# A change to a kernel

A Trainium2 kernel in raw Bass. Each change is traced through the code before it is run; then its result is given, and at the end why.

## The inputs

From the reference program:

~~~python
kernel_name = 'mk_hybrid_d1_jaxref_r8_39ab5f'
~~~

The reference program's inputs, by name, type and shape:

~~~text
L0_attn_a_content: float32 [4, 1024, 128]
L0_attn_a_Wq: float32 [128, 128]
L0_attn_a_Wk: float32 [128, 128]
L0_attn_a_Wv: float32 [128, 128]
L0_attn_b_w_qkv: float32 [384, 128]
L0_attn_b_w_out: float32 [128, 128]
L0_attn_b_b_out: float32 [128]
L0_ffn_router_w: float32 [128, 8]
L0_ffn_expert_bias: float32 [8]
L0_ffn_w1: float32 [8, 128, 128]
L0_ffn_w2: float32 [8, 128, 128]
L0_ffn_w3: float32 [8, 128, 128]
L0_ffn_sw1: float32 [128, 128]
L0_ffn_sw2: float32 [128, 128]
L0_ffn_sw3: float32 [128, 128]
~~~

## The kernel

This version passes the check below. Parts that the changes do not touch are left out, as marked.

~~~python
from contextlib import ExitStack
import numpy as np
import concourse.bass as bass
from concourse import mybir
F32 = mybir.dt.float32
BF16 = mybir.dt.bfloat16
ALU = mybir.AluOpType
ACT = mybir.ActivationFunctionType
AX = mybir.AxisListType
P = 128
B = 4
S = 1024
D = 128
HD = 8
NG = 4
GH = 4
GR = GH * HD
NT = S // P
TILES = B * NT
CHUNK = 512
CT = CHUNK // P
CHUNKS = B * S // CHUNK
HALVES = S // CHUNK
E = 8
NE = E + 1
PARTS = 3
PR = 32
MAXROW = PARTS * PR
VW = (HD + 1) * GH
EPS = 1e-5
SCALE = float(HD) ** -0.5
DMA = 16
class Buffers:
    pass
def allocate(nc, ctx):
    m = Buffers()
    def sb(name, shape, dt=F32):
        return ctx.enter_context(nc.sbuf_tensor(name, shape, dt))
    m.x = sb("x", [P, TILES * D])
    m.attn = sb("attn", [P, TILES * D])
    m.ident = sb("ident", [P, P])
    m.w_q = sb("w_q", [P, 2, 2, D])
# ... lines 43 to 46 left out
    m.w_router = sb("w_router", [P, E])
    m.e_bias = sb("e_bias", [P, E])
    m.w1 = sb("w1", [P, NE, D])
    m.w2 = sb("w2", [P, NE, D])
    m.w3 = sb("w3", [P, NE, D])
    m.gates = sb("gates", [P, TILES, NE])
    m.xn = sb("xn", [P, 2, CHUNK])
    m.xt = sb("xt", [P, 2, CHUNK])
    m.stats = sb("stats", [P, 2, CT, 6])
    m.mv_chunk = sb("mv_chunk", [P, 2, CT * 2])
    m.mv = sb("mv", [P, TILES * 2])
    m.rstd = sb("rstd", [P, TILES])
    m.expo = sb("expo", [P, TILES])
    m.qx = sb("qx", [P, NG, GH, S], BF16)
    m.kx = sb("kx", [P, NG, GH, S], BF16)
    m.probs = sb("probs", [P, 4, GH, S])
    m.room = m.probs[:, :, :, :].rearrange("p a h s -> p (a h s)")
    m.vg = sb("vg", [P, NG, NT, VW])
    m.causal = sb("causal", [P, P])
    m.w01 = sb("w01", [P, HD + 1])
    m.ps_one = ctx.enter_context(nc.psum_tensor("ps_one", [P, 2, CHUNK], F32))
    m.ps_two = ctx.enter_context(nc.psum_tensor("ps_two", [P, 2, 2 * CHUNK], F32))
    m.ps_sum = ctx.enter_context(nc.psum_tensor("ps_sum", [P, 2, CHUNK], F32))
    m.q_parts = nc.dram_tensor("q_parts", (B, PARTS, P, S), BF16, kind="Internal").ap()
    m.k_parts = nc.dram_tensor("k_parts", (B, PARTS, P, S), BF16, kind="Internal").ap()
    m.v_rows = nc.dram_tensor("v_rows", (B, NG, NT, P, GR), F32, kind="Internal").ap()
    return m
def tile_cols(tile):
    return bass.ds(tile * D, D)
def chunk_cols(chunk):
    return bass.ds(chunk * CHUNK, CHUNK)
def hold(eng, sem, value, passed):
    eng.wait_ge(sem, value)
    eng.sem_inc(passed, 1)
def over_chunks(eng, body, lead=0, start=0):
    pairs = (CHUNKS - lead - start) // 2
    def run(t, low, high):
        body(t, low, lambda k: low + k >= 0 and high + k < CHUNKS)
    for t in range(-lead, start):
        run(t, t, t)
    with eng.Fori(0, pairs) as i:
        for h in range(2):
            run(i * 2 + (start + h), start + h, start + h + 2 * pairs - 2)
    for t in range(start + 2 * pairs, CHUNKS):
        run(t, t, t)
def moments(dve, m, s, chunk, h):
    hold(dve, s.stats_kept, chunk, s.passed)
    for t in range(CT):
        dve.bn_stats(m.stats[:, h, t, :], m.x[:, tile_cols(chunk * CT + t)]).then_inc(s.moments, 1)
    hold(dve, s.moments, chunk * CT + CT, s.passed)
    for t in range(CT):
        dve.bn_aggr(m.mv_chunk[:, h, t * 2:t * 2 + 2], m.stats[:, h, t, :]).then_inc(s.stats_done, 1)
    hold(dve, s.stats_done, chunk * CT + CT, s.passed)
    dve.tensor_copy(m.mv[:, bass.ds(chunk * (CT * 2), CT * 2)], m.mv_chunk[:, h, :]).then_inc(s.stats_kept, 1)
def setup(nc, m, a):
    with ExitStack() as ctx:
        x_loaded = [ctx.enter_context(nc.semaphore(f"x_loaded{b}")) for b in range(B)]
        loaded = ctx.enter_context(nc.semaphore("loaded"))
        cleared = ctx.enter_context(nc.semaphore("cleared"))
        zeroed = ctx.enter_context(nc.semaphore("zeroed"))
        s = moment_semaphores(nc, ctx, "s")
        block = ctx.enter_context(nc.Block())
        loads = [
            (m.w_q[:, 0, 0, :], a["a_wq"]),
            (m.w_q[:, 1, 0, :], a["a_wk"]),
            (m.w_v[:, :], a["a_wv"]),
        ]
        @block.sync
        def _(sp):
            for b in range(B):
                sp.dma_start(m.x[:, b * NT * D:(b + 1) * NT * D].rearrange("p (t d) -> p t d", d=D),
                             a["x"][b, :, :].rearrange("(t p) d -> p t d", p=P)).then_inc(x_loaded[b], DMA)
            for out, src in loads:
                sp.dma_start(out, src).then_inc(loaded, DMA)
            sp.wait_ge(loaded, DMA * len(loads))
        @block.gpsimd
        def _(pool):
            pool.memset(m.kx[:, :, :, :].bitcast(F32), 0.0).then_inc(zeroed, 1)
            pool.memset(m.ident[:, :], 0.0).then_inc(cleared, 1)
            pool.memset(m.w01[:, :], 0.0).then_inc(cleared, 1)
            pool.memset(m.causal[:, :], 1.0).then_inc(cleared, 1)
            pool.memset(m.expo[:, :], -0.5)
            pool.memset(m.vg[:, :, :, GR:VW], 1.0)
            pool.memset(m.gates[:, :, E:NE], 1.0)
            pool.wait_ge(cleared, 3)
            pool.affine_select(out=m.causal[:, :], in_=m.causal[:, :], compare_op=ALU.is_ge, fill=0.0,
                               base=0, pattern=[[1, P]], channel_multiplier=-1)
            pool.affine_select(out=m.ident[:, :], in_=m.ident[:, :], compare_op=ALU.not_equal, fill=1.0,
                               base=0, pattern=[[-1, P]], channel_multiplier=1)
            pool.memset(m.w01[:, HD:HD + 1], 1.0)
        @block.vector
        def _(dve):
            dve.memset(m.qx[:, :, :, :].bitcast(F32), 0.0)
            dve.memset(m.ps_sum[:, :, :], 0.0)
            for chunk in range(CHUNKS):
                dve.wait_ge(x_loaded[chunk // HALVES], DMA)
                moments(dve, m, s, chunk, chunk % 2)
            dve.wait_ge(zeroed, 1)
            dve.memset(m.kx[MAXROW:MAXROW + PARTS, :, :, :], 1.0)
def moment_semaphores(nc, ctx, tag):
    def sem(name):
        return ctx.enter_context(nc.semaphore(f"{tag}_{name}"))
    s = Buffers()
    s.moments = sem("moments")
    s.stats_done = sem("stats_done")
    s.stats_kept = sem("stats_kept")
    s.passed = sem("passed_moments")
    return s
def norm_semaphores(nc, ctx, tag):
    def sem(name):
        return ctx.enter_context(nc.semaphore(f"{tag}_{name}"))
    s = Buffers()
    s.shifted = sem("shifted")
    s.rstd_done = sem("rstd_done")
    s.xn_done = sem("xn_done")
    s.turned = sem("turned")
    s.xt_done = sem("xt_done")
    return s
def norm_pool_rstd(pool, m, s):
    pool.tensor_scalar(m.rstd[:, :], m.mv[:, 1:2 * TILES:2], EPS, 0.0, ALU.add, ALU.add).then_inc(s.shifted, 1)
    pool.wait_ge(s.shifted, 1)
    pool.tensor_tensor(m.rstd[:, :], m.rstd[:, :], m.expo[:, :], ALU.pow).then_inc(s.rstd_done, 1)
def norm_dve_apply(dve, m, s, chunk, low):
    if low <= 0:
        dve.wait_ge(s.rstd_done, 1)
    if low >= 2:
        dve.wait_ge(s.turned, chunk - 1)
    for t in range(CT):
        tile = chunk * CT + t
        dve.tensor_scalar(m.xn[:, low % 2, t * P:(t + 1) * P], m.x[:, tile_cols(tile)],
                          m.mv[:, bass.ds(tile * 2, 1)], m.rstd[:, bass.ds(tile, 1)],
                          ALU.subtract, ALU.mult).then_inc(s.xn_done, 1)
def norm_pe_turn(pe, m, s, chunk, low):
    h = low % 2
    pe.wait_ge(s.xn_done, chunk * CT + CT)
    if low >= 2:
        pe.wait_ge(s.xt_done, chunk - 1)
    for t in range(CT):
        last = pe.transpose(m.ps_one[:, h, t * P:(t + 1) * P], m.xn[:, h, t * P:(t + 1) * P], m.ident[:, :])
    last.then_inc(s.turned, 1)
LOADS = 2 * PARTS * PARTS + 1
def load_group(sp, m, b, g, group_loaded):
    for p in range(PARTS):
        for c in range(PARTS):
            r = p * PR + c * HD
            for dst, src, part in ((m.qx, m.q_parts, p), (m.kx, m.k_parts, c)):
                rows = src[bass.ds(b, 1), part, g * GR:(g + 1) * GR, :]
                sp.dma_start(dst[r:r + HD, g, :, :].rearrange("p h s -> p (h s)"),
                             rows.rearrange("b (d h) s -> (b d) (h s)", h=GH)).then_inc(group_loaded[g], DMA)
    sp.dma_start(m.vg[:, g, :, 0:GR],
                 m.v_rows[bass.ds(b, 1), g, :, :, :].rearrange("b t p r -> p (b t) r")
                 ).then_inc(group_loaded[g], DMA)
def project(nc, m, layer, weights, later, group_loaded):
    rope = layer == "b"
    with ExitStack() as ctx:
        def sem(name):
            return ctx.enter_context(nc.semaphore(f"{layer}p_{name}"))
        s = norm_semaphores(nc, ctx, f"{layer}p")
        w_loaded = sem("w_loaded")
        later_loaded = sem("later_loaded")
# ... lines 207 to 214 left out
        low_done = sem("low_done")
        stored = [sem(f"stored{h}") for h in range(2)]
        staging_free = sem("staging_free")
        room = m.room
        prod = room[:, 0:4096].rearrange("p (h k n) -> p h k n", h=2, k=2)
        rest = room[:, 4096:6144].rearrange("p (h n) -> p h n", h=2)
        vbuf = room[:, 6144:7168].rearrange("p (h n) -> p h n", h=2)
        pbuf = room[:, 7168:10240].bitcast(BF16).rearrange("p (h c n) -> p h c n", h=2, c=PARTS)
        USES = 2 if rope else 1
        def source(h):
            return prod[:, h, 0, :] if rope else m.ps_two[:, h, :]
        block = ctx.enter_context(nc.Block())
        @block.sync
        def _(sp):
            for out, src in weights:
                sp.dma_start(out, src).then_inc(w_loaded, DMA)
            for out, src in later:
                sp.dma_start(out, src).then_inc(later_loaded, DMA)
            sp.sem_inc(staging_free, 2)
            def store(b, h):
                chunk = b * 2 + h
                sp.wait_ge(v_copied, chunk + 1)
                for t in range(CT):
                    out = m.v_rows[bass.ds(b, 1), :, h * CT + t, :, :].rearrange("b g p r -> p (b g) r")
                    sp.dma_start(out, vbuf[:, h, t * D:(t + 1) * D].rearrange("p (g r) -> p g r", g=NG)
                                 ).then_inc(stored[h], DMA)
                for c, part_done in enumerate((high, middle, low_done)):
                    sp.wait_ge(part_done, chunk + 1)
                    for i, dst in enumerate((m.q_parts, m.k_parts)):
                        out = dst[bass.ds(b, 1), c, :, h * CHUNK:(h + 1) * CHUNK].rearrange("b p n -> (b p) n")
                        sp.dma_start(out, pbuf[:, h, c, i * CHUNK:(i + 1) * CHUNK]).then_inc(stored[h], DMA)
                sp.wait_ge(stored[h], (b + 1) * (DMA * (2 * PARTS + CT)))
                sp.sem_inc(staging_free, 1)
            for b in range(2):
                for h in range(2):
                    store(b, h)
            for g in range(3):
                load_group(sp, m, 0, g, group_loaded)
            with sp.Fori(0, B - 2) as b:
                for h in range(2):
                    store(b + 2, h)
            if later:
                sp.wait_ge(later_loaded, DMA * len(later))
        @block.gpsimd
        def _(pool):
            norm_pool_rstd(pool, m, s)
            def body(t, low, has):
                if rope and has(2):
                    chunk, h = t + 2, low % 2
                    pool.wait_ge(product, chunk * 2 + 2)
                    pool.tensor_tensor(prod[:, h, 0, :], prod[:, h, 0, :], prod[:, h, 1, :], ALU.add
                                       ).then_inc(rotated, 1)
                if has(0):
                    h = low % 2
                    pool.wait_ge(middle, t + 1)
                    pool.tensor_tensor(pbuf[:, h, 2, :], rest[:, h, :], pbuf[:, h, 1, :], ALU.subtract
                                       ).then_inc(low_done, 1)
            over_chunks(pool, body, lead=2)
        @block.vector
        def _(dve):
            def body(t, low, has):
                if has(3):
                    norm_dve_apply(dve, m, s, t + 3, low + 3)
                if rope and has(1):
                    chunk, h = t + 1, (low + 1) % 2
                    if low + 1 <= 0:
                        dve.wait_ge(w_loaded, DMA * len(weights))
                    if low + 1 >= 2:
                        dve.wait_ge(rest1, chunk - 1)
                    for n in range(2):
                        dve.wait_ge(qk_done, chunk * 2 + n + 1)
                        half = low + 1 & 1
                        table = m.rope[:, n, half * CHUNK:(half + 1) * CHUNK].unsqueeze(1).to_broadcast([P, 2, CHUNK])
                        dve.tensor_tensor(prod[:, h, n, :].rearrange("p (i n) -> p i n", i=2),
                                          m.ps_two[:, n, :].rearrange("p (i n) -> p i n", i=2), table,
                                          ALU.mult).then_inc(product, 1)
                if has(0):
                    h = low % 2
                    dve.wait_ge(high, t + 1)
                    if low >= 2:
                        dve.wait_ge(low_done, t - 1)
                    dve.tensor_tensor(rest[:, h, :], source(h), pbuf[:, h, 0, :], ALU.subtract).then_inc(rest1, 1)
            over_chunks(dve, body, lead=3, start=2)
        @block.scalar
        def _(act):
            def body(t, low, has):
                if has(3):
                    h = (low + 3) % 2
                    act.wait_ge(s.turned, t + 4)
                    act.activation(m.xt[:, h, :], m.ps_one[:, h, :], ACT.Copy).then_inc(s.xt_done, 1)
                if has(1):
                    chunk, h = t + 1, (low + 1) % 2
                    act.wait_ge(staging_free, chunk + 1)
                    act.wait_ge(v_done, chunk + 1)
                    act.activation(vbuf[:, h, :], m.ps_sum[:, h, :], ACT.Copy).then_inc(v_copied, 1)
                    if rope:
                        act.wait_ge(rotated, chunk + 1)
                    else:
                        act.wait_ge(qk_done, chunk + 1)
                    act.activation(pbuf[:, h, 0, :], source(h), ACT.Copy).then_inc(high, 1)
                if has(0):
                    h = low % 2
                    act.wait_ge(rest1, t + 1)
                    act.activation(pbuf[:, h, 1, :], rest[:, h, :], ACT.Copy).then_inc(middle, 1)
            over_chunks(act, body, lead=3)
        @block.tensor
        def _(pe):
            def body(t, low, has):
                if has(1):
                    norm_pe_turn(pe, m, s, t + 1, low + 1)
                if has(0):
                    h = low % 2
                    if weights and low <= 0:
                        pe.wait_ge(w_loaded, DMA * len(weights))
                    pe.wait_ge(s.xt_done, t + 1)
                    for n in range(USES):
                        slot = n if rope else h
                        if rope and low >= 1:
                            pe.wait_ge(product, t * 2 + n - 1)
                        if not rope and low >= 2:
                            pe.wait_ge(rest1, t - 1)
                        for i in range(2):
                            last = pe.matmul(m.ps_two[:, slot, i * CHUNK:(i + 1) * CHUNK],
                                             m.w_q[:, i, n, :], m.xt[:, h, :], start=True, stop=True)
                        last.then_inc(qk_done, 1)
                    if low >= 2:
                        pe.wait_ge(v_copied, t - 1)
                    for k in range(CT):
                        last = pe.matmul(m.ps_sum[:, h, k * D:(k + 1) * D], m.xt[:, h, k * P:(k + 1) * P],
                                         m.w_v[:, :], start=True, stop=True, skip_group_check=True)
                    last.then_inc(v_done, 1)
            over_chunks(pe, body, lead=1, start=2)
def attend(nc, m, layer, group_loaded):
# ... lines 348 to 350 left out
    STEPS = NT * GH
    QUARTER = S // 4
    USES = STEPS + 2
    AHEAD = STEPS + 1 + NT
    with ExitStack() as ctx:
        def sem(name):
            return ctx.enter_context(nc.semaphore(f"{layer}t_{name}"))
        def sb(name, shape, dt=F32):
            return ctx.enter_context(nc.sbuf_tensor(f"{layer}t_{name}", shape, dt))
# ... lines 360 to 369 left out
        passed = sem("passed")
        passed_dve = sem("passed_dve")
# ... lines 372 to 379 left out
        block = ctx.enter_context(nc.Block())
# ... lines 381 to 410 left out
        def _(sp):
            def maxima(n, g):
                sp.wait_ge(split, 4 * n + 4)
                for c in range(PARTS):
                    sp.dma_start(m.qx[MAXROW + c:MAXROW + c + 1, g, :, :].rearrange("p h (t q) -> p (h t) q", q=P),
                                 mparts[:, c, :]).then_inc(max_loaded, DMA)
            def body(b, g, n_left, first):
                n = b * NG + g
                if n_left >= 4:
                    if not first:
                        sp.wait_ge(pv_done, STEPS * n)
                    load_group(sp, m, b + (g + 3) // NG, (g + 3) % NG, group_loaded)
                if n_left >= 2:
                    maxima(n + 1, (g + 1) % NG)
            maxima(0, 0)
            over_groups(sp, body)
        @block.gpsimd
        def _(pool):
            def split_max(n, count, first=False):
                hold(pool, two_read, count, passed)
                if not first:
                    hold(pool, max_loaded, DMA * PARTS * n, passed)
                pool.tensor_copy(mparts[:, 0, :], turned_max[:, :]).then_inc(split, 1)
                pool.wait_ge(split, 4 * n + 1)
                pool.tensor_tensor(left[:, :], turned_max[:, :], mparts[:, 0, :], ALU.subtract).then_inc(split, 1)
                hold(pool, split, 4 * n + 2, passed)
                pool.tensor_copy(mparts[:, 1, :], left[:, :]).then_inc(split, 1)
                pool.wait_ge(split, 4 * n + 3)
                pool.tensor_tensor(mparts[:, 2, :], left[:, :], mparts[:, 1, :], ALU.subtract).then_inc(split, 1)
            def body(b, g, n_left, first):
                n = b * NG + g
                for jj, j in enumerate(order):
                    if masked_after:
                        pool.wait_ge(exp_done, (n * STEPS + jj * GH + GH) * 2)
                        if not (first and jj < 2):
                            pool.wait_ge(pv_done, n * STEPS + 4 * (jj - 1))
                        pool.tensor_tensor(pdiag[:, jj % 2, :, :], m.probs[:, jj % 4, :, j * P:(j + 1) * P],
                                           m.causal[:, :].unsqueeze(1).to_broadcast([P, GH, P]),
                                           ALU.mult).then_inc(masked, 1)
                    if jj == 5 and n_left >= 2:
                        done = min(STEPS - NT + 2, scores_beside(n_left)) + (0 if first else 1) + 1
                        split_max(n + 1, uses_before(n, n_left, first) + done)
            split_max(0, STEPS + 1, first=True)
            over_groups(pool, body)
        @block.scalar
        def _(act):
            def copy_sums(n, half):
                act.wait_ge(pv_done, (n + 1) * STEPS - 2 * (1 - half))
                act.activation(sums[:, half * CHUNK:(half + 1) * CHUNK], m.ps_sum[:, half, :],
                               ACT.Copy).then_inc(o_copied, 1)
            def body(b, g, n_left, first):
                n = b * NG + g
                for jj in range(NT):
                    if not (first and jj < 4):
                        act.wait_ge(pv_done, n * STEPS + 4 * (jj - 3))
                    for hh in range(GH):
                        for half in range(2):
                            act.wait_ge(t_filled, (n * STEPS + jj * GH + hh) * 2 + half + 1)
                            act.activation(m.probs[:, jj % 4, hh, half * CHUNK:(half + 1) * CHUNK],
                                           m.ps_one[:, half, :], ACT.Exp, scale=SCALE).then_inc(exp_done, 1)
                        if not first and (jj, hh) in ((0, 2), (1, 0)):
                            copy_sums(n - 1, jj)
            over_groups(act, body)
            for half in range(2):
                copy_sums(n_groups - 1, half)
        @block.vector
        def _(dve):
# ... lines 478 to 486 left out
            def finish(n, b, g, slot, count):
                dve.wait_ge(two_filled, count + 1)
                src = m.ps_two[:, slot, :].rearrange("p (t h r) -> p t h r", t=NT, h=GH)
                dve.reciprocal(recip[:, :, :, :], src[:, :, :, HD:HD + 1]).then_inc(o_step, 1)
                dve.wait_ge(o_step, n * 3 + 1)
                dve.tensor_tensor(heads[:, :, :, :], src[:, :, :, 0:HD],
                                  recip[:, :, :, :].to_broadcast([P, NT, GH, HD]), ALU.mult).then_inc(two_read, 1)
                hold(dve, two_read, count + 1, passed_dve)
                dest = m.x if masked_after else m.attn
# ... lines 496 to 498 left out
                if masked_after:
                    dve.tensor_tensor(cols, cols, flat, ALU.add).then_inc(o_step, 2)
                else:
                    dve.tensor_copy(cols, flat).then_inc(o_step, 2)
            def body(b, g, n_left, first):
                n = b * NG + g
                for k, (_, kind, v) in enumerate(uses(n_left, first)):
                    count, slot = uses_before(n, n_left, first) + k, (slot_of(g, first) + k) % 2
                    if kind == "score":
                        ahead, hh, i = score_step(v)
                        take_max((g + ahead) % 2, hh, i, slot, count)
                    elif kind == "sums":
                        finish(n - 1, *((b, g - 1) if g else (b - 1, NG - 1)), slot, count)
                    else:
                        copy_max(slot, count, n + 1)
# ... lines 514 to 521 left out
        def _(pe):
# ... lines 523 to 542 left out
            def weigh(n, g, jj, quarter, first):
# ... lines 544 to 546 left out
                if quarter == 0:
                    pe.wait_ge(exp_done, (n * STEPS + jj * GH + GH) * 2)
                lo, hi, edge = quarter * QUARTER, (quarter + 1) * QUARTER, (j + 1) * P
                if not masked_after:
# ... lines 551 to 569 left out
            def body(b, g, n_left, first):
                n = b * NG + g
                todo = uses(n_left, first)
                k = 0
                def exponents(jj, hh, half):
                    u = (n * STEPS + jj * GH + hh) * 2 + half
                    if not (first and jj == 0 and hh == 0):
                        pe.wait_ge(exp_done, u - 1)
                    pe.matmul(m.ps_one[:, half, :], m.kx[:, g, hh, order[jj] * P:(order[jj] + 1) * P],
                              m.qx[:, g, hh, half * CHUNK:(half + 1) * CHUNK], start=True, stop=True
                              ).then_inc(t_filled, 1)
                pe.wait_ge(max_loaded, DMA * PARTS * (n + 1))
                for step in range(STEPS):
                    jj, hh = divmod(step, GH)
                    exponents(jj, hh, 0)
                    while k < len(todo) and todo[k][0] == step:
                        _, kind, v = todo[k]
                        count, slot = uses_before(n, n_left, first) + k, (slot_of(g, first) + k) % 2
                        if kind == "score":
                            ahead, sh, i = score_step(v)
                            sg = (g + ahead) % NG
                            if sh == 0 and i == 0:
                                pe.wait_ge(group_loaded[sg], DMA * LOADS * (b + (g + ahead) // NG + 1))
                            slot_free(count)
                            score(sg, sh, i, slot)
                        elif kind == "sums":
                            turn_sums(n - 1, slot, count)
                        else:
                            turn_max((g + 1) % 2, slot, count)
                        k += 1
                    exponents(jj, hh, 1)
                    if jj:
                        weigh(n, g, jj - 1, hh, first)
                    elif not first:
                        weigh(n - 1, (g - 1) % NG, NT - 1, hh, False)
            for v in range(STEPS + NT):
                if v % STEPS == 0:
                    pe.wait_ge(group_loaded[v // STEPS], DMA * LOADS)
                if v == STEPS:
                    turn_max(0, 0, STEPS)
                count = v + v // STEPS
                slot_free(count, first=count < 2)
                score(v // STEPS, v // NT % GH, v % NT, count % 2)
            over_groups(pe, body)
            for quarter in range(4):
                weigh(n_groups - 1, NG - 1, NT - 1, quarter, False)
            turn_sums(n_groups - 1, uses_in_all % 2, uses_in_all)
def project_out(nc, m):
    with ExitStack() as ctx:
        def sem(name):
            return ctx.enter_context(nc.semaphore(f"o_{name}"))
        s = moment_semaphores(nc, ctx, "o")
        passed_pool = sem("passed_pool")
        copied = sem("copied")
        turned = sem("turned")
        at_done = sem("at_done")
        mixed = sem("mixed")
        biased = sem("biased")
        added = sem("added")
        mix = m.room[:, 0:2 * CHUNK].rearrange("p (h n) -> p h n", h=2)
        block = ctx.enter_context(nc.Block())
        @block.scalar
        def _(act):
            def body(t, low, has):
                if has(2):
                    if low + 2 >= 2:
                        act.wait_ge(turned, t + 1)
                    act.activation(m.xn[:, low % 2, :], m.attn[:, chunk_cols(t + 2)], ACT.Copy).then_inc(copied, 1)
                if has(1):
                    h = (low + 1) % 2
                    act.wait_ge(turned, t + 2)
                    act.activation(m.xt[:, h, :], m.ps_one[:, h, :], ACT.Copy).then_inc(at_done, 1)
            over_chunks(act, body, lead=2)
        @block.tensor
        def _(pe):
            def body(t, low, has):
                if has(1):
                    h = (low + 1) % 2
                    pe.wait_ge(copied, t + 2)
                    for k in range(CT):
                        last = pe.transpose(m.ps_one[:, h, k * P:(k + 1) * P], m.xn[:, h, k * P:(k + 1) * P],
                                            m.ident[:, :])
                    last.then_inc(turned, 1)
                if has(0):
                    h = low % 2
                    pe.wait_ge(at_done, t + 1)
                    if low >= 2:
                        pe.wait_ge(biased, t - 1)
                    for k in range(CT):
                        last = pe.matmul(m.ps_two[:, h, k * D:(k + 1) * D], m.xt[:, h, k * P:(k + 1) * P],
                                         m.w_out[:, :], start=True, stop=True, skip_group_check=True)
                    last.then_inc(mixed, 1)
            over_chunks(pe, body, lead=1, start=2)
        @block.gpsimd
        def _(pool):
            def body(t, low, has):
                x = m.x[:, chunk_cols(t)]
                hold(pool, biased, t + 1, passed_pool)
                pool.tensor_tensor(x, x, mix[:, low % 2, :], ALU.add).then_inc(added, 1)
            over_chunks(pool, body)
        @block.vector
        def _(dve):
            def body(t, low, has):
                if has(2):
                    h = low % 2
                    dve.wait_ge(mixed, t + 3)
                    if low >= 0:
                        dve.wait_ge(added, t + 1)
                    bias = m.b_out[:, :].unsqueeze(1).to_broadcast([P, CT, D])
                    dve.tensor_tensor(mix[:, h, :].rearrange("p (t d) -> p t d", t=CT),
                                      m.ps_two[:, h, 0:CHUNK].rearrange("p (t d) -> p t d", t=CT),
                                      bias, ALU.add).then_inc(biased, 1)
                if has(0):
                    hold(dve, added, t + 1, s.passed)
                    moments(dve, m, s, t, low % 2)
            over_chunks(dve, body, lead=2)
def route(nc, m, xt_all, layer):
    with_moments = layer == "a"
    with ExitStack() as ctx:
        def sem(name):
            return ctx.enter_context(nc.semaphore(f"{layer}r_{name}"))
        s = norm_semaphores(nc, ctx, f"{layer}r")
        mom = moment_semaphores(nc, ctx, f"{layer}r") if with_moments else None
        kept = sem("kept")
        scored, taken = sem("scored"), sem("taken")
        step, exped, ranked = sem("step"), sem("exped"), sem("ranked")
        room = m.room[:, B * S:]
        def scratch(n):
            return room[:, n * TILES * E:(n + 1) * TILES * E].rearrange("p (t e) -> p t e", e=E)
        logits, prob, sel, eq, rank, hot, sel2, hot2 = (scratch(n) for n in range(8))
        small = room[:, 8 * TILES * E:8 * TILES * E + 4 * TILES].rearrange("p (k t) -> p k t", k=4)
        block = ctx.enter_context(nc.Block())
        @block.gpsimd
        def _(pool):
            if with_moments:
                pool.wait_ge(mom.stats_kept, CHUNKS)
            norm_pool_rstd(pool, m, s)
            for e in range(E):
                pool.memset(rank[:, :, e:e + 1], float(E - e)).then_inc(ranked, 1)
        @block.scalar
        def _(act):
            def body(t, low, has):
                h = low % 2
                act.wait_ge(s.turned, t + 1)
                if low >= 2:
                    act.wait_ge(scored, t - 1)
                act.activation(m.xt[:, h, :], m.ps_one[:, h, :], ACT.Copy).then_inc(s.xt_done, 1)
                act.activation(xt_all[:, chunk_cols(t)], m.ps_one[:, h, :], ACT.Copy).then_inc(kept, 1)
            over_chunks(act, body, start=2)
            act.wait_ge(step, 2)
            act.activation(prob, prob, ACT.Exp).then_inc(exped, 1)
        @block.tensor
        def _(pe):
            def body(t, low, has):
                if has(1):
                    if low + 1 >= 2:
                        pe.wait_ge(kept, t)
                    norm_pe_turn(pe, m, s, t + 1, low + 1)
                if has(0):
                    h = low % 2
                    pe.wait_ge(s.xt_done, t + 1)
                    if low >= 2:
                        pe.wait_ge(taken, t - 1)
                    for k in range(CT):
                        last = pe.matmul(m.ps_sum[:, h, k * E:(k + 1) * E], m.xt[:, h, k * P:(k + 1) * P],
                                         m.w_router[:, :], start=True, stop=True, skip_group_check=True)
                    last.then_inc(scored, 1)
            over_chunks(pe, body, lead=1, start=2)
        @block.vector
        def _(dve):
            flat = room[:, 0:TILES * E]
            if with_moments:
                over_chunks(dve, lambda t, low, has: moments(dve, m, mom, t, low % 2), start=2)
            def body(t, low, has):
                if has(2):
                    norm_dve_apply(dve, m, s, t + 2, low + 2)
                if has(0):
                    dve.wait_ge(scored, t + 1)
                    dve.tensor_copy(flat[:, bass.ds(t * (CT * E), CT * E)], m.ps_sum[:, low % 2, 0:CT * E]
                                    ).then_inc(taken, 1)
            over_chunks(dve, body, lead=2)
            def wide(k):
                return small[:, k, :].unsqueeze(2).to_broadcast([P, TILES, E])
            done = [0]
            def chain(ins):
                done[0] += 1
                ins.then_inc(step, 1)
                dve.wait_ge(step, done[0])
            dve.wait_ge(taken, CHUNKS)
            chain(dve.tensor_reduce(small[:, 0, :], logits, AX.X, ALU.max))
            chain(dve.tensor_tensor(prob, logits, wide(0), ALU.subtract))
            dve.wait_ge(exped, 1)
            chain(dve.tensor_reduce(small[:, 1, :], prob, AX.X, ALU.add))
            chain(dve.reciprocal(small[:, 1, :], small[:, 1, :]))
            chain(dve.tensor_tensor(prob, prob, wide(1), ALU.mult))
            bias = m.e_bias[:, :].unsqueeze(1).to_broadcast([P, TILES, E])
            chain(dve.tensor_tensor(sel, prob, bias, ALU.add))
            dve.wait_ge(ranked, E)
            for src, out in ((sel, hot), (sel2, hot2)):
                chain(dve.tensor_reduce(small[:, 2, :], src, AX.X, ALU.max))
                chain(dve.tensor_tensor(eq, src, wide(2), ALU.is_equal))
                chain(dve.tensor_tensor(eq, eq, rank, ALU.mult))
                chain(dve.tensor_reduce(small[:, 3, :], eq, AX.X, ALU.max))
                chain(dve.tensor_tensor(out, rank, wide(3), ALU.is_equal))
                if out is hot:
                    chain(dve.scalar_tensor_tensor(sel2, hot, -3.0e38, sel, ALU.mult, ALU.add))
            chain(dve.tensor_tensor(hot, hot, hot2, ALU.add))
            chain(dve.tensor_tensor(m.gates[:, :, 0:E], hot, prob, ALU.mult))
def experts(nc, m, xt_all, layer, out):
    last_layer = out is not None
    with ExitStack() as ctx:
        def sem(name):
            return ctx.enter_context(nc.semaphore(f"{layer}e_{name}"))
# ... lines 783 to 788 left out
        passed = sem("passed")
        put = sem("put")
        s = None if last_layer else moment_semaphores(nc, ctx, f"{layer}e")
        stored = [sem(f"stored{h}") for h in range(2)]
        acc_free = sem("acc_free")
# ... lines 794 to 798 left out
        block = ctx.enter_context(nc.Block())
        gates_flat = m.gates[:, :, :].rearrange("p t e -> p (t e)")
        @block.tensor
        def _(pe):
            def hidden(b, k):
                h, e = divmod(k, NE)
                x1 = xt_all[:, bass.ds((b * 2 + h) * CHUNK, CHUNK)]
                pe.matmul(m.ps_two[:, k % 2, 0:CHUNK], m.w1[:, e, :], x1, start=True, stop=True)
                pe.matmul(m.ps_two[:, k % 2, CHUNK:2 * CHUNK], m.w3[:, e, :], x1, start=True, stop=True
                          ).then_inc(h_done, 1)
            def output(b, k):
                e = k % NE
                pe.wait_ge(a_done, b * (2 * NE) + k + 1)
                if k >= 2:
                    pe.wait_ge(acc_done, (b * (2 * NE) + k - 1) * CT)
                for t in range(CT):
                    last = pe.matmul(m.ps_one[:, k % 2, t * D:(t + 1) * D], hid[:, k % 2, t * P:(t + 1) * P],
                                     m.w2[:, e, :], start=True, stop=True, skip_group_check=True)
                last.then_inc(y_done, 1)
            with pe.Fori(0, B) as b:
                hidden(b, 0)
                for k in range(2 * NE):
                    if k + 1 < 2 * NE:
                        hidden(b, k + 1)
                    output(b, k)
                pe.wait_ge(acc_done, (b + 1) * (2 * NE * CT))
        @block.scalar
        def _(act):
            with act.Fori(0, B) as b:
                for k in range(2 * NE):
                    act.wait_ge(h_done, b * (2 * NE) + k + 1)
                    act.activation(silu[:, k % 2, :], m.ps_two[:, k % 2, 0:CHUNK], ACT.Silu).then_inc(s_done, 1)
        @block.vector
        def _(dve):
            def begin(b, h):
# ... lines 834 to 837 left out
                dve.tensor_copy(gate[:, h, :, :].rearrange("p t e -> p (t e)"),
                                gates_flat[:, bass.ds(chunk * (CT * NE), CT * NE)]).then_inc(begun, 1)
            def gather(b, k):
                h, e = divmod(k, NE)
                before = (b * (2 * NE) + k) * CT
                dve.wait_ge(y_done, b * (2 * NE) + k + 1)
                if e == 0:
                    dve.wait_ge(begun, (b * 2 + h) * 2 + 2)
                else:
                    dve.wait_ge(acc_done, before)
                for t in range(CT):
                    part = acc[:, h, t * D:(t + 1) * D]
                    dve.scalar_tensor_tensor(part, m.ps_one[:, k % 2, t * D:(t + 1) * D], gate[:, h, t, e:e + 1],
                                             part, ALU.mult, ALU.add).then_inc(acc_done, 1)
                if e == NE - 1:
                    hold(dve, acc_done, before + CT, passed)
                    if not last_layer:
                        dve.tensor_copy(m.x[:, chunk_cols(b * 2 + h)], acc[:, h, :]).then_inc(put, 1)
                        dve.wait_ge(put, b * 2 + h + 1)
                        moments(dve, m, s, b * 2 + h, h)
            with dve.Fori(0, B) as b:
                for k in range(2 * NE):
                    if k % NE == 0:
                        begin(b, k // NE)
                    dve.wait_ge(s_done, b * (2 * NE) + k + 1)
                    dve.tensor_tensor(hid[:, k % 2, :], silu[:, k % 2, :], m.ps_two[:, k % 2, CHUNK:2 * CHUNK],
                                      ALU.mult).then_inc(a_done, 1)
                    if k:
                        gather(b, k - 1)
                gather(b, 2 * NE - 1)
        if last_layer:
            @block.sync
            def _(sp):
                sp.sem_inc(acc_free, 2)
                rows = out.rearrange("b (h t p) d -> p b h t d", p=P, t=CT)
                with sp.Fori(0, B) as b:
                    for h in range(2):
                        sp.wait_ge(acc_done, (b * (2 * NE) + (h + 1) * NE) * CT)
                        sp.dma_start(rows[:, bass.ds(b, 1), h, :, :].rearrange("p b t d -> p (b t) d"),
                                     acc[:, h, :].rearrange("p (t d) -> p t d", t=CT)).then_inc(stored[h], DMA)
                        sp.wait_ge(stored[h], DMA * (b + 1))
                        sp.sem_inc(acc_free, 1)
def build(nc, a, out):
    with ExitStack() as ctx:
        m = allocate(nc, ctx)
        xt_all = m.room[:, 0:B * S]
        group_loaded = {layer: [ctx.enter_context(nc.semaphore(f"{layer}_group_loaded{g}")) for g in range(NG)]
# ... lines 885 to 891 left out
        setup(nc, m, a)
        project(nc, m, "a", [], expert_loads, group_loaded["a"])
        attend(nc, m, "a", group_loaded["a"])
        route(nc, m, xt_all, "a")
        experts(nc, m, xt_all, "a", None)
# ... lines 897 to 925 left out
    rows = np.stack([np.concatenate([cos, cos]), np.concatenate([-sin, sin])])
    rows = np.broadcast_to(rows[:, None, :, None, :], (2, NG, 2 * half, GH, S)).reshape(2, P, S)
    return np.ascontiguousarray(rows.transpose(1, 0, 2)).astype(np.float32)
def kernel(**inputs):
# ... lines 930 to 934 left out
    args = {k[3:]: nc.dram_tensor(k, v.shape, F32, kind="ExternalInput").ap() for k, v in arrays.items()}
    out = nc.dram_tensor("out_dram", (B, S, D), F32, kind="ExternalOutput").ap()
# ... lines 937 to 940 left out
~~~

## The check

Each version is built for the chip and then run in the instruction-level simulator with its race detector on. The run must end, and the outputs must be finite and agree with the reference within bounds. A version can fail by a data race, a semaphore race, a deadlock, NaN or inf, wrong values, a read of memory that it has not written, or a refusal by the build. The simulator fills memory that was never written with NaN and refuses most reads of bytes that still belong to an earlier tile.

## Change 1, to the kernel above

~~~diff
--- before.py
+++ after.py
@@ -53,10 +53,11 @@
     m.xn = sb("xn", [P, 2, CHUNK])
     m.xt = sb("xt", [P, 2, CHUNK])
     m.stats = sb("stats", [P, 2, CT, 6])
-    m.mv_chunk = sb("mv_chunk", [P, 2, CT * 2])
-    m.mv = sb("mv", [P, TILES * 2])
+    m.mv = sb("mv", [P, 2, CT, 2])
+    m.shifted = sb("shifted", [P, 2, CT])
+    m.mean = sb("mean", [P, TILES])
     m.rstd = sb("rstd", [P, TILES])
-    m.expo = sb("expo", [P, TILES])
+    m.expo = sb("expo", [P, CT])
     m.qx = sb("qx", [P, NG, GH, S], BF16)
     m.kx = sb("kx", [P, NG, GH, S], BF16)
     m.probs = sb("probs", [P, 4, GH, S])
@@ -67,9 +68,8 @@
     m.ps_one = ctx.enter_context(nc.psum_tensor("ps_one", [P, 2, CHUNK], F32))
     m.ps_two = ctx.enter_context(nc.psum_tensor("ps_two", [P, 2, 2 * CHUNK], F32))
     m.ps_sum = ctx.enter_context(nc.psum_tensor("ps_sum", [P, 2, CHUNK], F32))
-    m.q_parts = nc.dram_tensor("q_parts", (B, PARTS, P, S), BF16, kind="Internal").ap()
-    m.k_parts = nc.dram_tensor("k_parts", (B, PARTS, P, S), BF16, kind="Internal").ap()
-    m.v_rows = nc.dram_tensor("v_rows", (B, NG, NT, P, GR), F32, kind="Internal").ap()
+    m.qk_parts = nc.dram_tensor("qk_parts", (B, PARTS, 2, P, S), BF16, kind="Internal").ap()
+    m.v_rows = nc.dram_tensor("v_rows", (B, NT, P, D), F32, kind="Internal").ap()
     return m
 def tile_cols(tile):
     return bass.ds(tile * D, D)
@@ -89,15 +89,33 @@
             run(i * 2 + (start + h), start + h, start + h + 2 * pairs - 2)
     for t in range(start + 2 * pairs, CHUNKS):
         run(t, t, t)
+def moment_semaphores(nc, ctx, tag):
+    def sem(name):
+        return ctx.enter_context(nc.semaphore(f"{tag}_{name}"))
+    s = Buffers()
+    s.moments = sem("moments")
+    s.stats_done = sem("stats_done")
+    s.stats_kept = sem("stats_kept")
+    s.shifted = sem("shifted")
+    s.rstd_done = sem("rstd_done")
+    s.passed_dve = sem("passed_dve")
+    s.passed_pool = sem("passed_pool")
+    return s
 def moments(dve, m, s, chunk, h):
-    hold(dve, s.stats_kept, chunk, s.passed)
+    hold(dve, s.rstd_done, chunk + 1, s.passed_dve)
     for t in range(CT):
         dve.bn_stats(m.stats[:, h, t, :], m.x[:, tile_cols(chunk * CT + t)]).then_inc(s.moments, 1)
-    hold(dve, s.moments, chunk * CT + CT, s.passed)
+    hold(dve, s.moments, chunk * CT + CT, s.passed_dve)
     for t in range(CT):
-        dve.bn_aggr(m.mv_chunk[:, h, t * 2:t * 2 + 2], m.stats[:, h, t, :]).then_inc(s.stats_done, 1)
-    hold(dve, s.stats_done, chunk * CT + CT, s.passed)
-    dve.tensor_copy(m.mv[:, bass.ds(chunk * (CT * 2), CT * 2)], m.mv_chunk[:, h, :]).then_inc(s.stats_kept, 1)
+        dve.bn_aggr(m.mv[:, h, t, :], m.stats[:, h, t, :]).then_inc(s.stats_done, 1)
+    hold(dve, s.stats_done, chunk * CT + CT, s.passed_dve)
+    dve.tensor_copy(m.mean[:, bass.ds(chunk * CT, CT)], m.mv[:, h, :, 0]).then_inc(s.stats_kept, 1)
+def deviations(pool, m, s, chunk, h):
+    hold(pool, s.stats_kept, chunk + 1, s.passed_pool)
+    pool.tensor_scalar(m.shifted[:, h, :], m.mv[:, h, :, 1], EPS, 0.0, ALU.add, ALU.add).then_inc(s.shifted, 1)
+    hold(pool, s.shifted, chunk + 1, s.passed_pool)
+    pool.tensor_tensor(m.rstd[:, bass.ds(chunk * CT, CT)], m.shifted[:, h, :], m.expo[:, :],
+                       ALU.pow).then_inc(s.rstd_done, 1)
 def setup(nc, m, a):
     with ExitStack() as ctx:
         x_loaded = [ctx.enter_context(nc.semaphore(f"x_loaded{b}")) for b in range(B)]
@@ -134,6 +152,11 @@
             pool.affine_select(out=m.ident[:, :], in_=m.ident[:, :], compare_op=ALU.not_equal, fill=1.0,
                                base=0, pattern=[[-1, P]], channel_multiplier=1)
             pool.memset(m.w01[:, HD:HD + 1], 1.0)
+            pool.sem_inc(s.rstd_done, 2)
+            for chunk in range(CHUNKS):
+                deviations(pool, m, s, chunk, chunk % 2)
+            pool.wait_ge(zeroed, 1)
+            pool.memset(m.kx[MAXROW:MAXROW + PARTS, :, :, :], 1.0)
         @block.vector
         def _(dve):
             dve.memset(m.qx[:, :, :, :].bitcast(F32), 0.0)
@@ -141,40 +164,21 @@
             for chunk in range(CHUNKS):
                 dve.wait_ge(x_loaded[chunk // HALVES], DMA)
                 moments(dve, m, s, chunk, chunk % 2)
-            dve.wait_ge(zeroed, 1)
-            dve.memset(m.kx[MAXROW:MAXROW + PARTS, :, :, :], 1.0)
-def moment_semaphores(nc, ctx, tag):
-    def sem(name):
-        return ctx.enter_context(nc.semaphore(f"{tag}_{name}"))
-    s = Buffers()
-    s.moments = sem("moments")
-    s.stats_done = sem("stats_done")
-    s.stats_kept = sem("stats_kept")
-    s.passed = sem("passed_moments")
-    return s
 def norm_semaphores(nc, ctx, tag):
     def sem(name):
         return ctx.enter_context(nc.semaphore(f"{tag}_{name}"))
     s = Buffers()
-    s.shifted = sem("shifted")
-    s.rstd_done = sem("rstd_done")
     s.xn_done = sem("xn_done")
     s.turned = sem("turned")
     s.xt_done = sem("xt_done")
     return s
-def norm_pool_rstd(pool, m, s):
-    pool.tensor_scalar(m.rstd[:, :], m.mv[:, 1:2 * TILES:2], EPS, 0.0, ALU.add, ALU.add).then_inc(s.shifted, 1)
-    pool.wait_ge(s.shifted, 1)
-    pool.tensor_tensor(m.rstd[:, :], m.rstd[:, :], m.expo[:, :], ALU.pow).then_inc(s.rstd_done, 1)
 def norm_dve_apply(dve, m, s, chunk, low):
-    if low <= 0:
-        dve.wait_ge(s.rstd_done, 1)
     if low >= 2:
         dve.wait_ge(s.turned, chunk - 1)
     for t in range(CT):
         tile = chunk * CT + t
         dve.tensor_scalar(m.xn[:, low % 2, t * P:(t + 1) * P], m.x[:, tile_cols(tile)],
-                          m.mv[:, bass.ds(tile * 2, 1)], m.rstd[:, bass.ds(tile, 1)],
+                          m.mean[:, bass.ds(tile, 1)], m.rstd[:, bass.ds(tile, 1)],
                           ALU.subtract, ALU.mult).then_inc(s.xn_done, 1)
 def norm_pe_turn(pe, m, s, chunk, low):
     h = low % 2
@@ -184,17 +188,17 @@
     for t in range(CT):
         last = pe.transpose(m.ps_one[:, h, t * P:(t + 1) * P], m.xn[:, h, t * P:(t + 1) * P], m.ident[:, :])
     last.then_inc(s.turned, 1)
-LOADS = 2 * PARTS * PARTS + 1
+LOADS = 2 * PARTS + 1
 def load_group(sp, m, b, g, group_loaded):
     for p in range(PARTS):
-        for c in range(PARTS):
-            r = p * PR + c * HD
-            for dst, src, part in ((m.qx, m.q_parts, p), (m.kx, m.k_parts, c)):
-                rows = src[bass.ds(b, 1), part, g * GR:(g + 1) * GR, :]
-                sp.dma_start(dst[r:r + HD, g, :, :].rearrange("p h s -> p (h s)"),
-                             rows.rearrange("b (d h) s -> (b d) (h s)", h=GH)).then_inc(group_loaded[g], DMA)
+        rows = slice(p * PR, p * PR + PARTS * HD)
+        for c, (dst, first_part, parts) in enumerate(((m.qx, p, 1), (m.kx, 0, PARTS))):
+            src = m.qk_parts[bass.ds(b, 1), first_part:first_part + parts, c, g * GR:(g + 1) * GR, :]
+            src = src.rearrange("b c (d h) s -> (b c) d (h s)", h=GH)
+            sp.dma_start(dst[rows, g, :, :].rearrange("p h s -> p (h s)"),
+                         src.to_broadcast([PARTS, HD, GH * S])).then_inc(group_loaded[g], DMA)
     sp.dma_start(m.vg[:, g, :, 0:GR],
-                 m.v_rows[bass.ds(b, 1), g, :, :, :].rearrange("b t p r -> p (b t) r")
+                 m.v_rows[bass.ds(b, 1), :, :, g * GR:(g + 1) * GR].rearrange("b t p r -> p (b t) r")
                  ).then_inc(group_loaded[g], DMA)
 def project(nc, m, layer, weights, later, group_loaded):
     rope = layer == "b"
@@ -234,16 +238,14 @@
             def store(b, h):
                 chunk = b * 2 + h
                 sp.wait_ge(v_copied, chunk + 1)
-                for t in range(CT):
-                    out = m.v_rows[bass.ds(b, 1), :, h * CT + t, :, :].rearrange("b g p r -> p (b g) r")
-                    sp.dma_start(out, vbuf[:, h, t * D:(t + 1) * D].rearrange("p (g r) -> p g r", g=NG)
-                                 ).then_inc(stored[h], DMA)
+                tokens = m.v_rows[bass.ds(b, 1), h * CT:(h + 1) * CT, :, :].rearrange("b t p r -> p (b t) r")
+                sp.dma_start(tokens, vbuf[:, h, :].rearrange("p (t r) -> p t r", t=CT)).then_inc(stored[h], DMA)
                 for c, part_done in enumerate((high, middle, low_done)):
                     sp.wait_ge(part_done, chunk + 1)
-                    for i, dst in enumerate((m.q_parts, m.k_parts)):
-                        out = dst[bass.ds(b, 1), c, :, h * CHUNK:(h + 1) * CHUNK].rearrange("b p n -> (b p) n")
-                        sp.dma_start(out, pbuf[:, h, c, i * CHUNK:(i + 1) * CHUNK]).then_inc(stored[h], DMA)
-                sp.wait_ge(stored[h], (b + 1) * (DMA * (2 * PARTS + CT)))
+                    rows = m.qk_parts[bass.ds(b, 1), c, :, :, h * CHUNK:(h + 1) * CHUNK]
+                    sp.dma_start(rows.rearrange("b i p n -> p (b i) n"),
+                                 pbuf[:, h, c, :].rearrange("p (i n) -> p i n", i=2)).then_inc(stored[h], DMA)
+                sp.wait_ge(stored[h], (b + 1) * (DMA * (PARTS + 1)))
                 sp.sem_inc(staging_free, 1)
             for b in range(2):
                 for h in range(2):
@@ -257,7 +259,6 @@
                 sp.wait_ge(later_loaded, DMA * len(later))
         @block.gpsimd
         def _(pool):
-            norm_pool_rstd(pool, m, s)
             def body(t, low, has):
                 if rope and has(2):
                     chunk, h = t + 2, low % 2
@@ -619,7 +620,6 @@
         def sem(name):
             return ctx.enter_context(nc.semaphore(f"o_{name}"))
         s = moment_semaphores(nc, ctx, "o")
-        passed_pool = sem("passed_pool")
         copied = sem("copied")
         turned = sem("turned")
         at_done = sem("at_done")
@@ -664,9 +664,13 @@
         def _(pool):
             def body(t, low, has):
                 x = m.x[:, chunk_cols(t)]
-                hold(pool, biased, t + 1, passed_pool)
+                hold(pool, biased, t + 1, s.passed_pool)
                 pool.tensor_tensor(x, x, mix[:, low % 2, :], ALU.add).then_inc(added, 1)
-            over_chunks(pool, body)
+                if low > 0:
+                    deviations(pool, m, s, t - 1, 1 - low % 2)
+            pool.sem_inc(s.rstd_done, 2)
+            over_chunks(pool, body, start=2)
+            deviations(pool, m, s, CHUNKS - 1, 1)
         @block.vector
         def _(dve):
             def body(t, low, has):
@@ -680,7 +684,7 @@
                                       m.ps_two[:, h, 0:CHUNK].rearrange("p (t d) -> p t d", t=CT),
                                       bias, ALU.add).then_inc(biased, 1)
                 if has(0):
-                    hold(dve, added, t + 1, s.passed)
+                    hold(dve, added, t + 1, s.passed_dve)
                     moments(dve, m, s, t, low % 2)
             over_chunks(dve, body, lead=2)
 def route(nc, m, xt_all, layer):
@@ -702,8 +706,8 @@
         @block.gpsimd
         def _(pool):
             if with_moments:
-                pool.wait_ge(mom.stats_kept, CHUNKS)
-            norm_pool_rstd(pool, m, s)
+                pool.sem_inc(mom.rstd_done, 2)
+                over_chunks(pool, lambda t, low, has: deviations(pool, m, mom, t, low % 2))
             for e in range(E):
                 pool.memset(rank[:, :, e:e + 1], float(E - e)).then_inc(ranked, 1)
         @block.scalar
@@ -738,16 +742,18 @@
         @block.vector
         def _(dve):
             flat = room[:, 0:TILES * E]
-            if with_moments:
-                over_chunks(dve, lambda t, low, has: moments(dve, m, mom, t, low % 2), start=2)
-            def body(t, low, has):
+            def body(t, low, has):
+                if with_moments and has(4):
+                    moments(dve, m, mom, t + 4, low % 2)
                 if has(2):
+                    if with_moments:
+                        dve.wait_ge(mom.rstd_done, t + 5)
                     norm_dve_apply(dve, m, s, t + 2, low + 2)
                 if has(0):
                     dve.wait_ge(scored, t + 1)
                     dve.tensor_copy(flat[:, bass.ds(t * (CT * E), CT * E)], m.ps_sum[:, low % 2, 0:CT * E]
                                     ).then_inc(taken, 1)
-            over_chunks(dve, body, lead=2)
+            over_chunks(dve, body, lead=4)
             def wide(k):
                 return small[:, k, :].unsqueeze(2).to_broadcast([P, TILES, E])
             done = [0]
@@ -865,6 +871,11 @@
                     if k:
                         gather(b, k - 1)
                 gather(b, 2 * NE - 1)
+        if not last_layer:
+            @block.gpsimd
+            def _(pool):
+                pool.sem_inc(s.rstd_done, 2)
+                over_chunks(pool, lambda t, low, has: deviations(pool, m, s, t, low % 2))
         if last_layer:
             @block.sync
             def _(sp):
~~~

### Trace

1. The hunks in order.
- allocate: `mv` becomes [P,2,CT,2]; new `shifted`, `mean`; `expo` shrinks to [P,CT].
- DRAM: `qk_parts` (B,PARTS,2,P,S) replaces q/k parts; `v_rows` becomes (B,NT,P,D).
- `moments` holds on `rstd_done` and writes `mv`, `mean`; new `deviations` on GpSimd reads `mv`, `expo`, writes `shifted`, `rstd`.
- setup: GpSimd adds 2 to `rstd_done`, runs `deviations` per chunk, takes over the `kx` ones memset.
- `norm_pool_rstd` and its wait go; `norm_dve_apply` reads `mean`.
- `load_group`: `LOADS` 7, broadcast source.
- `store`: 4 DMAs per chunk.
- project: GpSimd loses its rstd call.
- project_out, route, experts: `deviations` added on GpSimd; route interleaves `moments`, lead 4.

2. Who writes `expo` before its first read? The writer is in setup on GpSimd: `pool.memset(m.expo[:, :], -0.5)`, with no `then_inc`. The three `cleared` increments sit on the `ident`, `w01` and `causal` memsets, all issued before it. So `pool.wait_ge(cleared, 3)` says nothing about the `expo` memset finishing. In the passing version the first reader was `norm_pool_rstd` in `project`, a later block. That call is removed.

3. The first reader is now in the setup block itself: `pool.tensor_tensor(m.rstd[...], m.shifted[:, h, :], m.expo[:, :], ALU.pow)` for chunk 0. Does any wait before it depend on the memset's completion?
- `hold(pool, s.stats_kept, 1)` is met by the vector `tensor_copy`. That chain goes back to `x_loaded[0]`, `moments`, `stats_done` and `rstd_done` >= 1.
- `rstd_done` >= 1 is met by `pool.sem_inc(s.rstd_done, 2)`, a sequencer increment. The Trainium skill, "PSUM — Partial Sum Buffer", states that an increment made by the sequencer needs earlier instructions only to be dispatched, so it is no completion signal.
- `hold(pool, s.shifted, 1)` is met by the `tensor_scalar` of the same call. It is issued on GpSimd after the memset, and its increment reports its own completion.

Does the completion of that later `tensor_scalar` cover the earlier memset? Both span all 128 partitions. The Trainium skill, "GPSIMD Engine Reference", states that each core serves its own 16 partitions of every instruction, starts the next one once it has finished its share, and that an instruction completes when all eight cores are done. Its warning concerns partitions written by a different core. Here each core reads the `expo` partitions it wrote itself. `shifted` >= 1 therefore comes after every core has passed the memset, and that hold closes the read.

4. `kx` ones memset. It is preceded by `pool.wait_ge(zeroed, 1)`, the increment attached to the zeroing memset. Partitions 96 to 98 are ordered write after write. The builder accepting a GpSimd memset that starts at partition 96 is not settled by printed lines. The same engine already writes SBUF by memset, and 96 is a core boundary (6×16).

5. Setup handshake. `rstd_done` starts at 2.
- Chunk 0 holds for 1, and chunk 1 holds for 2. Both are met by the initial increment of 2.
- Chunk 2 holds for 3, which is `deviations(0)` finished. That call read `mv[:,0]`, the slot chunk 2 overwrites.
- Chunk 7 holds for 8, which is `deviations(5)`, slot 1.

The vector `tensor_copy` of chunk 0 from `mv[:,0,:,0]` precedes `stats_kept` 1, hence `deviations(0)`, hence chunk 2. `shifted[:,0]` is rewritten in `deviations(2)` after `stats_kept` 3, which follows `rstd_done` 3. No cycle arises.

6. Can the wait for 1 be met by different increments? The count jumps from 0 to 2 in one step. The next increment needs `stats_kept` 1, which comes after chunk 0's hold. The wait for 2 in chunk 1 may see the value 3. All increments come from one engine, and the value 2 is first reached by the `sem_inc`. The meeting increment is unique for each wait.

7. `load_group`. For p = 1 the rows are 32 to 55. For q the source is part 1, shape [1,8,4096], broadcast to [3,8,4096], so row 32+c·8+d holds part 1. For k the source is parts 0 to 2, so row 32+c·8+d holds part c. This matches the old `part` choices. The destination is [24,4096] against a [3,8,4096] source, with equal element counts. The count is 3×2+1 = 7 = `LOADS`, so the tensor wait is for 112 per group. A repeated source is allowed by the Trainium skill, "DMA: Bandwidth & Descriptors". Whether the builder matches differing ranks is not shown.

8. `store`. One `v_rows` DMA [128,4,128] and three part DMAs [128,2,512] give 4×16 = 64 per call, equal to `DMA * (PARTS + 1)`. With b = 3 the wait is for 256. Columns g·32 to g·32+31 of `v_rows` are group g, as the old `(g r)` split had it. `pbuf` index i = 0 is q and 1 is k, matching c in `load_group`. The loads of batch 0 follow the `stored` waits.

9. project without the `rstd_done` wait. `mean` and `rstd` come from setup (layer a) or experts (layer b), both earlier blocks.

10. project_out. GpSimd runs t = 0, 1, then pairs 2 to 7 with `low` 2 or 3. For t = 1 it calls `deviations(0)` with slot 0, and for t = 2 `deviations(1)` with slot 1. The tail calls chunk 7 with slot 1. Vector `moments(2)` needs `deviations(0)`, which comes after the add of chunk 1. That add needs `biased` 2, issued in vector step −1. The add of chunk 7 needs `biased` 8, from vector step 5, and `moments(4)` before it needs `deviations(2)` from GpSimd step 3. The chain always points backward.

11. route, layer a. With lead 4 there are 2 pairs, so t = −4..−1, then 0..3, then 4..7. `has(4)` holds at high 2 and 3 (6 and 7 < 8). Chunk c = t+2 waits for `rstd_done` c+3, which is `deviations(c)`. `moments(t+4)` waits for t+5, which is `deviations(t+2)`, fed by moments two steps earlier. `mean` for chunk c precedes `stats_kept` c+1. In layer b, `rstd` comes from project_out.

12. experts, layer a. GpSimd mirrors step 5 with slot `low % 2` equal to h. Its last increment brings `rstd_done` to 10. The vector's highest hold is 8.

13. Weighing. The counts, slots and layouts agree throughout, and no deadlock or wrong value follows from the printed lines. The riskiest new access is the `ALU.pow` read of `expo` inside setup, whose memset carries no increment. It rests on `hold(pool, s.shifted, chunk + 1, s.passed_pool)`, a wait on a later instruction of the same engine. A detector that does not extend that completion to earlier GpSimd instructions would report a data race there. The rank-mismatched broadcast DMA is a smaller build risk. The forecast is a pass.

Verdict before the run: it passes the check (chance of passing: 62 in 100).

### Result

The version failed with a data race.

~~~text
RaceCondition: Serialization hazard (Pool instruction with Q7 core 6 writing SBUF partitions 96-111 then Pool instruction with Q7 core 0 writing SBUF partitions 96-111): the earlier instruction is Pool instruction #31 and engine Pool is only synchronized with Pool instructions through #30 when the current instruction issues; two Q7 cores both reading, or both writing, the same 16 SBUF partitions at the same time can corrupt data and hang the Pool engine (seen on trn2 hardware). Make the Pool engine wait for the earlier instruction's completion before it issues the current one.
Earlier instruction:
I-123 :  PL TensorTensor out=[dt.float32@rstd_set+28:[[32, 128], [1, 4]]] in=[dt.float32@shifted_set+4:[[8, 128], [1, 4]], dt.float32@expo_set:[[4, 128], [1, 4]]] op=AluOpType.pow  update:S[s_rstd_done]++1
Current instruction:
I-125 :  PL Memset wait:S[zeroed]>=1 out=[dt.bfloat16@kx_set+1572864:[[16384, 3], [1, 16384]]] mode=Const constant=16256 
~~~

## Trying a fix

The message names Pool instruction #31, I-123: the `ALU.pow` `tensor_tensor` of `deviations` for chunk 7, since `rstd_set+28` is 7 × 4. It starts at partition 0, so core 6 writes partitions 96-111. I-125 is the `kx` ones memset moved to GpSimd by the change. Cores count from its start partition, 96, so core 0 writes there. `hold(pool, s.shifted, chunk + 1, s.passed_pool)` covers only through #30, and `pool.wait_ge(zeroed, 1)` concerns a much earlier memset. Core 0 can reach the memset before core 6 finishes the power. The repair needs a wait for that power's completion: `rstd_done` receives 2 plus one per chunk, hence `CHUNKS + 2`. Waiting directly before the memset keeps it on GpSimd. No other printed GpSimd instruction added by the change starts off partition 0.

~~~diff
--- before.py
+++ after.py
@@ -157,4 +157,5 @@
                 deviations(pool, m, s, chunk, chunk % 2)
             pool.wait_ge(zeroed, 1)
+            pool.wait_ge(s.rstd_done, CHUNKS + 2)
             pool.memset(m.kx[MAXROW:MAXROW + PARTS, :, :, :], 1.0)
         @block.vector
~~~

The count of 10 includes the last power's own increment, so the memset cannot start while core 6 still works on I-123. All contributions are already issued by GpSimd ahead of the wait, so it adds no cycle, and no later increment of `rstd_done` exists in setup. The remaining risk is a fault hidden behind this early stop, in the broadcast loads or the interleaved statistics of later blocks. Their counts and slots agree, so a pass is likely. Chance of passing: 80 in 100.

The patched version passed the check.

The run confirms that the wait for 10 closes the reported overlap and that no second fault shows in the simulator; the patched version was not run on a chip. The patch cures the fault and keeps the memset on GpSimd. It gives up only the overlap of this memset with the last power.

## Why change 1 failed

The deciding rule comes from the message: two Q7 cores may not both read, or both write, the same 16 partitions at once. Here both write, and the rule applies although the tensors differ. Cores are counted from the instruction's start partition. In the passing kernel this memset ran on the vector engine, so no second GpSimd core was involved. The message reports corruption and hangs on trn2, and this kernel was not run on a chip.

The trace in hindsight. Step 4 visited the memset and closed it wrongly. It checked only the earlier writer of `kx`: "Partitions 96 to 98 are ordered write after write." It then treated the start partition as a build question, and "96 is a core boundary (6×16)" left out that the count of cores restarts at the instruction's own start. It never looked at the GpSimd instruction directly before the memset.

The printed code showed the gap. This memset starts at `MAXROW`, the GpSimd instructions before it start at partition 0, and nothing in the GpSimd block of setup waits on `s.rstd_done`, so the last power is still unconfirmed.

Step 13 ranked the `expo` read and the broadcast DMA as the risks. The patched version keeps both unchanged and the check accepts them. The counts in steps 5 to 12 hold on a recount.

To carry over. When two GpSimd compute instructions start at different partitions, count the cores of each from its own start partition. Where different cores would both read, or both write, the same 16 partitions, check that a wait or an explicit drain between the two covers the completion of the earlier one, even when the tensors differ.
